# A change to a kernel

A Trainium2 kernel in raw Bass. Each change is traced through the code before it is run; then its result is given, and at the end why.

## The kernel

This version passes the check below.

~~~python
from contextlib import ExitStack
import concourse.bass as bass
from concourse import mybir
P = 128
G = 4
COL_TILES = 4
PAIRS_C = 4
PAIRS_G = COL_TILES * PAIRS_C
TILE = P // COL_TILES
GROUPS_B = 8
ROWS_G = P // GROUPS_B
PAIRS_B = GROUPS_B * PAIRS_G
RING = 8
HIDDEN = 6
BATCH = 4
ROWS_SP = 16
SP_FIELD = 21
TILES_SP = (1, 1, 2, 2)
PLACED = 2
SP_PLACE = 20
SP_FIRST = 13
LOOK = (11, 18)
LOOK_TILES = (4, 4)
CHUNKS = 7
CHUNK_ROWS = 14
PART_ROWS = CHUNKS * CHUNK_ROWS
STEPS = (slice(0, 4), slice(4, 7))
STEP_FIRST = 1
SPREAD = (1, 5)
FIRST_FIELDS = 13
def layout(n_fields, n_dense):
    at, cols = 0, {}
    for name, width in (("offset", n_fields), ("w", TILE), ("fin", GROUPS_B * TILE), ("d", 2 * TILE), ("bias_a", 1),
                        ("bias_s", 1), ("dense_w", n_dense), ("fin_b", 1), ("ident", P),
                        ("look_base", 1), ("look_row", CHUNK_ROWS)):
        cols[name] = slice(at, at + width)
        at += width
    return cols, at
def attention_fm(nc, dense, sparse, tables, params, sp_index, out):
    f32, i32 = mybir.dt.float32, mybir.dt.int32
    ALU, ACT, AX = mybir.AluOpType, mybir.ActivationFunctionType, mybir.AxisListType
    B, F = sparse.shape
    V, D = tables.shape[1:]
    N_DENSE = dense.shape[1]
    T = B // P
    QUADS = T // G
    PAIRS = F * (F - 1) // 2
    GROUPS = -(-PAIRS // PAIRS_G)
    BANKS = -(-GROUPS // GROUPS_B)
    FULL = BANKS - 1
    LAST = PAIRS - (GROUPS - 1) * PAIRS_G
    LAST_C = -(-LAST // COL_TILES)
    EARLY_PAIRS = FULL * PAIRS_B
    END_GROUPS = GROUPS - FULL * GROUPS_B
    WIDTH = (GROUPS - 1) * PAIRS_G + LAST_C * COL_TILES
    COPIES = F - 1
    LOOKS = len(LOOK)
    WHOLE = V // PART_ROWS
    REST = V - WHOLE * PART_ROWS
    assert WHOLE == P - 1 and 0 < REST and CHUNK_ROWS * D <= PAIRS_C * P
    LOOKED = [(n, g) for n in range(LOOKS) for g in range(G - LOOK_TILES[n], G)]
    LOOK_STEPS = len(LOOKED) * len(STEPS)
    def tiles_through_look(n):
        return sum(LOOK_TILES[:n + 1])
    def look_step(f):
        step = f - STEP_FIRST
        if 0 <= step < LOOK_STEPS:
            return *LOOKED[step // len(STEPS)], step % len(STEPS)
    def looked_tile(f):
        step = look_step(f - 1)
        if step and step[2] == len(STEPS) - 1:
            return step[:2]
    for n in range(LOOKS):
        assert STEP_FIRST + tiles_through_look(n) * len(STEPS) < LOOK[n]
    assert (LOOK[-1] - 1) * LOOK[-1] // 2 < (GROUPS_B + 2) * PAIRS_G
    def gathers_of(f):
        if f in LOOK:
            return G - LOOK_TILES[LOOK.index(f)]
        return G - PLACED if f == SP_FIELD else G
    PLACED_COLS = slice((G - PLACED) * D, G * D)
    assert FIRST_FIELDS <= SP_FIRST < SP_PLACE < SP_FIELD and len(TILES_SP) == QUADS and max(TILES_SP) <= PLACED
    assert G * D == P and B % (P * G) == 0 and RING < GROUPS and 1 < END_GROUPS
    pieces = []
    for f in range(F):
        a, end = f * (f - 1) // 2, f * (f + 1) // 2
        while a < end:
            b = min(end, (a // PAIRS_G + 1) * PAIRS_G)
            pieces.append((f, a, b))
            a = b
    PIECES = len(pieces)
    def pieces_before_field(f):
        return sum(1 for piece in pieces if piece[0] < f)
    def pieces_through_group(g):
        return sum(1 for piece in pieces if piece[1] < (g + 1) * PAIRS_G)
    def groups_of(f):
        first, end = f * (f - 1) // 2 // PAIRS_G, f * (f + 1) // 2 // PAIRS_G
        return list(range(first, GROUPS if f == F - 1 else end)) if f else []
    batch_ends = [gr for gr in range(GROUPS) if gr == GROUPS - 1 or
                  gr % BATCH == BATCH - 1 and gr < FULL * GROUPS_B or
                  gr == GROUPS - 4]
    assert groups_of(F - 1) == [GROUPS - 3, GROUPS - 2, GROUPS - 1] and groups_of(F - 2) == [GROUPS - 4]
    BATCHES = len(batch_ends)
    def batches_through_group(gr):
        return 1 + sum(1 for end in batch_ends if end < gr)
    def place(gr):
        return gr % BATCH * 2 + gr % GROUPS_B // BATCH
    EARLY_FIELD = 1 + next(f for f in range(F) if FULL * GROUPS_B in groups_of(f))
    assert EARLY_FIELD < F - 1
    def pairs_c(gr):
        return PAIRS_C if gr < GROUPS - 1 else LAST_C
    cols, _ = layout(F, N_DENSE)
    ctx = ExitStack()
    with ctx:
        def sb(name, shape, dt=f32):
            return ctx.enter_context(nc.sbuf_tensor(name, shape, dt))
        def psum(name, shape):
            return ctx.enter_context(nc.psum_tensor(name, shape, f32))
        def sem(name):
            return ctx.enter_context(nc.semaphore(name))
        par = sb("par", [P, params.shape[1]])
        ids = sb("ids", [P, T, F], i32)
        clamped = sb("clamped", [P, T, F])
        wrap = sb("wrap", [P, T, F])
        moved = sb("moved", [P, T, F])
        rows_first = sb("rows_first", [P, G, FIRST_FIELDS], i32)
        rows = sb("rows", [P, T, F], i32)
        emb = sb("emb", [P, F, G * D])
        emb_placed = sb("emb_placed", [P, QUADS, PLACED * D])
        sp_ids = sb("sp_ids", [T, P], i32)
        sp_clamped = sb("sp_clamped", [T, P])
        sp_wrap = sb("sp_wrap", [T, P])
        sp_rows = sb("sp_rows", [T, P], i32)
        look_table = sb("look_table", [P, LOOKS, CHUNKS, CHUNK_ROWS * D])
        look_id = sb("look_id", [P, LOOKS, T])
        look_part = sb("look_part", [P, LOOKS, T])
        look_chunk = sb("look_chunk", [P, LOOKS, T])
        look_i = sb("look_i", [P, LOOKS, T])
        look_now = sb("look_now", [P, LOOKS, G])
        look_mask = sb("look_mask", [P, LOOKS, T, CHUNK_ROWS])
        onehot = sb("onehot", [P, CHUNKS, G * P])
        look_masked = sb("look_masked", [P, D, CHUNK_ROWS])
        emb_t = sb("emb_t", [P, COPIES, P])
        ring = sb("ring", [P, RING, PAIRS_C, COL_TILES, P])
        hidden = sb("hidden", [P, HIDDEN, PAIRS_C * P])
        second_s = sb("second_s", [P, PAIRS_C * P])
        second_f = sb("second_f", [P, PAIRS_C * P])
        score = sb("score", [P, G, WIDTH])
        final = sb("final", [P, G, WIDTH])
        expd = sb("expd", [P, G, PAIRS])
        weighed = sb("weighed", [P, G, PAIRS])
        neg_max = sb("neg_max", [P, G])
        neg_max_early = sb("neg_max_early", [P, G])
        neg_max_late = sb("neg_max_late", [P, G])
        rise = sb("rise", [P, G])
        fade = sb("fade", [P, G])
        early = sb("early", [P, 2, G])
        late = sb("late", [P, 2, G])
        faded = sb("faded", [P, 2, G])
        total = sb("total", [P, 2, G])
        inv = sb("inv", [P, G])
        pooled = sb("pooled", [P, T])
        feats = sb("feats", [P, T, N_DENSE])
        feats_w = sb("feats_w", [P, T, N_DENSE])
        linear = sb("linear", [P, T])
        linear_b = sb("linear_b", [P, T])
        logit = sb("logit", [P, T])
        decay = sb("decay", [P, T])
        decay1 = sb("decay1", [P, T])
        prob = sb("prob", [P, T])
        turned = [psum(f"turned{i}", [P, PAIRS_C * P]) for i in range(2)]
        first = [psum(f"first{i}", [P, PAIRS_C * P]) for i in range(2)]
        sums_s = psum("sums_s", [P, PAIRS_C * P])
        sums_f = psum("sums_f", [P, PAIRS_C * P])
        back_s = psum("back_s", [P, PAIRS_C, P])
        back_f = psum("back_f", [P, PAIRS_C, P])
        looked_rows = back_s[:].rearrange("p c b -> p (c b)")[:, 0:CHUNK_ROWS * D]
        chunk_of = back_f[:].rearrange("p c b -> p (c b)")
        ids_in = sem("ids_in")
        offsets_in = sem("offsets_in")
        par_in = sem("par_in")
        feats_in = sem("feats_in")
        rows_steps = sem("rows_steps")
        rows_first_ready = sem("rows_first_ready")
        rows_ready = sem("rows_ready")
        sp_ids_in = sem("sp_ids_in")
        sp_steps = sem("sp_steps")
        sp_rows_ready = sem("sp_rows_ready")
        sp_gathered = sem("sp_gathered")
        sp_quads_ready = sem("sp_quads_ready")
        placed_gathered = sem("placed_gathered")
        placed = sem("placed")
        gathered = [sem(f"gathered{f}") for f in range(F)]
        transposed = sem("transposed")
        look_table_in = [sem(f"look_table_in{n}") for n in range(len(LOOK))]
        look_table_zero = sem("look_table_zero")
        look_id_steps = sem("look_id_steps")
        look_mask_made = sem("look_mask_made")
        look_now_made = sem("look_now_made")
        chunks_spread = sem("chunks_spread")
        onehot_made = sem("onehot_made")
        looked = sem("looked")
        look_masked_done = sem("look_masked_done")
        look_summed = sem("look_summed")
        emb_copied = sem("emb_copied")
        pieces_done = sem("pieces_done")
        first_done = sem("first_done")
        relu_done = sem("relu_done")
        scores_done = sem("scores_done")
        finals_done = sem("finals_done")
        second_s_done = sem("second_s_done")
        second_f_done = sem("second_f_done")
        second_f_end_done = sem("second_f_end_done")
        back_s_done = sem("back_s_done")
        back_f_done = sem("back_f_done")
        score_done = sem("score_done")
        score_end_done = sem("score_end_done")
        final_done = sem("final_done")
        early_max_done = sem("early_max_done")
        early_exp_done = sem("early_exp_done")
        early_num_done = sem("early_num_done")
        late_max_done = sem("late_max_done")
        max_done = sem("max_done")
        rise_done = sem("rise_done")
        fade_done = sem("fade_done")
        late_exp_done = sem("late_exp_done")
        late_num_done = sem("late_num_done")
        faded_done = sem("faded_done")
        total_done = sem("total_done")
        inv_done = sem("inv_done")
        pooled_done = sem("pooled_done")
        linear_steps = sem("linear_steps")
        logit_done = sem("logit_done")
        decay_done = sem("decay_done")
        decay1_done = sem("decay1_done")
        prob_done = sem("prob_done")
        stored = sem("stored")
        def scores_in_bank(places):
            return back_s[:].rearrange("p c (e g j) -> p e g c j", g=G, j=COL_TILES)[:, places]
        def finals_in_bank(places):
            return back_f[:].rearrange("p c (j e g) -> p e g c j", e=GROUPS_B, g=G)[:, places]
        every = slice(0, GROUPS_B)
        end_whole = slice(0, GROUPS_B, 2)
        end_last = slice(place(GROUPS - 1), place(GROUPS - 1) + 1)
        assert END_GROUPS == BATCH + 1
        def pairs_of(tile, gr, n):
            cut = tile[:, :, gr * PAIRS_G:(gr + n) * PAIRS_G]
            return cut.rearrange("p g (e c j) -> p e g c j", c=PAIRS_C, j=COL_TILES)
        block = ctx.enter_context(nc.Block())
        @block.sync
        def _(sp):
            sp.dma_start(ids[:], sparse.rearrange("(p t) f -> p t f", t=T)).then_inc(ids_in, 16)
            sp.dma_start(feats[:], dense.rearrange("(p t) n -> p t n", t=T)).then_inc(feats_in, 16)
            sp.dma_start(sp_ids[:], sp_index).then_inc(sp_ids_in, 16)
            sp.wait_ge(look_table_zero, 1)
            for n, f in enumerate(LOOK):
                if n:
                    sp.wait_ge(look_table_in[n - 1], 48)
                whole = tables[f, 0:WHOLE * PART_ROWS].rearrange("(p c i) d -> p c (i d)", p=WHOLE, c=CHUNKS)
                most = WHOLE // 16 * 16
                sp.dma_start(look_table[0:most, n], whole[0:most]).then_inc(look_table_in[n], 16)
                sp.dma_start(look_table[most:WHOLE, n], whole[most:]).then_inc(look_table_in[n], 16)
                rest = tables[f:f + 1, WHOLE * PART_ROWS:].rearrange("f i d -> f (i d)")
                sp.dma_start(look_table[WHOLE:, n].rearrange("p c e -> p (c e)")[:, 0:REST * D], rest
                             ).then_inc(look_table_in[n], 16)
            stacked = tables.rearrange("f v d -> (f v) d")
            sp.wait_ge(sp_rows_ready, 1)
            tiles = 0
            for q in range(QUADS):
                for i in range(PLACED - TILES_SP[q], PLACED):
                    t = q * G + G - PLACED + i
                    for p in range(0, P, ROWS_SP):
                        _, at = nc.values_load_multi_w_load_instructions(
                            sp_rows[t:t + 1, p:p + ROWS_SP], engines=(mybir.EngineType.SP,), min_val=0,
                            max_val=F * V - 1, skip_runtime_bounds_check_because="rows are clamped to their table")
                        for k in range(ROWS_SP):
                            sp.dma_start(emb_placed[p + k:p + k + 1, q, i * D:(i + 1) * D],
                                         stacked[bass.ds(at[k], 1), :]).then_inc(sp_gathered, 16)
                    tiles += 1
                    sp.wait_ge(sp_gathered, tiles * P * 16)
                sp.sem_inc(sp_quads_ready, 1)
            sp.wait_ge(prob_done, 1)
            sp.dma_start(out.rearrange("(p t) -> p t", t=T), prob[:]).then_inc(stored, 16)
            sp.wait_ge(stored, 16)
        @block.gpsimd
        def _(pool):
            stacked = tables.rearrange("f v d -> (f v) d")
            pool.wait_ge(rows_first_ready, 1)
            for q in range(QUADS):
                for f in range(F):
                    if q == 0 and f == FIRST_FIELDS:
                        pool.wait_ge(rows_ready, 1)
                    if q == 0 and f == SP_FIRST:
                        for n in range(QUADS):
                            for i in range(PLACED - TILES_SP[n]):
                                t = n * G + G - PLACED + i
                                pool.indirect_dma_start(
                                    emb_placed[:, n, i * D:(i + 1) * D], None, stacked,
                                    bass.IndirectOffsetOnAxis(ap=rows[:, t, SP_FIELD:SP_FIELD + 1], axis=0),
                                ).then_inc(placed_gathered, 16)
                    if q and gathers_of(f):
                        pool.wait_ge(transposed, (q - 1) * F + f + 1)
                    for g in range(gathers_of(f)):
                        if q == 0 and f < FIRST_FIELDS:
                            row = rows_first[:, g, f:f + 1]
                        else:
                            row = rows[:, q * G + g, f:f + 1]
                        pool.indirect_dma_start(
                            emb[:, f, g * D:(g + 1) * D], None, stacked, bass.IndirectOffsetOnAxis(ap=row, axis=0),
                        ).then_inc(gathered[f], 16)
        @block.tensor
        def _(pe):
            ident = par[:, cols["ident"]]
            w = par[:, cols["w"]]
            fin = par[:, cols["fin"]].rearrange("p (e r) -> p e r", e=GROUPS_B)
            d_sel = par[:, cols["d"]].rearrange("p (e r) -> p e r", e=2)
            pe.wait_ge(par_in, 16)
            with pe.Fori(0, QUADS) as q:
                def spread_chunks(n):
                    if n:
                        pe.wait_ge(onehot_made, q * (LOOKS * CHUNKS) + n * CHUNKS)
                    else:
                        pe.wait_ge(look_now_made, q + 1)
                    for g in range(G - LOOK_TILES[n], G):
                        number = look_now[:, n, g:g + 1].broadcast_to((P, P))
                        mm = nc.tensor.matmul(chunk_of[:, g * P:(g + 1) * P], number, ident, start=True, stop=True)
                    mm.then_inc(chunks_spread, 1)
                def look_up(n, g, part):
                    pe.wait_ge(look_table_in[n], 48)
                    pe.wait_ge(onehot_made, q * (LOOKS * CHUNKS) + n * CHUNKS + STEPS[part].stop)
                    if part == 0 and LOOKED.index((n, g)):
                        pe.wait_ge(look_masked_done, q * len(LOOKED) + LOOKED.index((n, g)))
                    for c in range(STEPS[part].start, STEPS[part].stop):
                        mm = nc.tensor.matmul(looked_rows, onehot[:, c, g * P:(g + 1) * P], look_table[:, n, c, :],
                                              start=c == 0, stop=c == CHUNKS - 1)
                    mm.then_inc(looked, 1)
                def beside(f):
                    if f in SPREAD:
                        spread_chunks(SPREAD.index(f))
                    if look_step(f):
                        look_up(*look_step(f))
                def transpose_step(f):
                    if f in LOOK:
                        pe.wait_ge(look_summed, q * len(LOOKED) + tiles_through_look(LOOK.index(f)))
                    if gathers_of(f):
                        pe.wait_ge(gathered[f], (q + 1) * (16 * gathers_of(f)))
                    if f == SP_FIELD:
                        pe.wait_ge(placed, q + 1)
                    if f >= 2:
                        pe.wait_ge(emb_copied, q * COPIES + (f - 1))
                    nc.tensor.transpose(turned[f % 2][:, 0:P], emb[:, f, :], ident).then_inc(transposed, 1)
                def first_products(gr):
                    pe.wait_ge(pieces_done, q * PIECES + pieces_through_group(gr))
                    if gr >= 2:
                        pe.wait_ge(relu_done, q * GROUPS + (gr - 1))
                    n = pairs_c(gr)
                    for j in range(COL_TILES):
                        mm = nc.tensor.matmul(first[gr % 2][j * TILE:(j + 1) * TILE, 0:n * P], w,
                                              ring[:, gr % RING, 0:n, j, :], start=True, stop=True)
                    mm.then_inc(first_done, 1)
                def final_products(gr):
                    n, e = gr // GROUPS_B, gr % GROUPS_B
                    if e == 0 and n:
                        pe.wait_ge(second_f_done, q * FULL + n)
                    row = fin[:, place(gr), :]
                    for j in range(COL_TILES):
                        mm = nc.tensor.matmul(sums_f[j * TILE:(j + 1) * TILE, 0:pairs_c(gr) * P], row,
                                              ring[:, gr % RING, 0:pairs_c(gr), j, :], start=e == 0,
                                              stop=e == GROUPS_B - 1 or gr >= GROUPS - 2, skip_group_check=True)
                    mm.then_inc(finals_done, 1)
                def score_products(batch):
                    first_gr, end = batch_ends[batch - 1] + 1 if batch else 0, batch_ends[batch]
                    n = first_gr // GROUPS_B
                    pe.wait_ge(relu_done, q * GROUPS + (end + 1))
                    if first_gr % GROUPS_B == 0 and n:
                        pe.wait_ge(second_s_done, q * BANKS + n)
                    for gr in range(first_gr, end + 1):
                        tile, half = place(gr) // 2, place(gr) % 2
                        cut = slice(0, pairs_c(gr) * P)
                        mm = nc.tensor.matmul(sums_s[tile * TILE:(tile + 1) * TILE, cut], d_sel[:, half, :],
                                              hidden[:, gr % HIDDEN, cut], start=half == 0,
                                              stop=half == 1 or gr >= FULL * GROUPS_B, skip_group_check=True)
                    mm.then_inc(scores_done, 1)
                def finals_back(n):
                    if n < FULL:
                        pe.wait_ge(second_f_done, q * FULL + (n + 1))
                    else:
                        pe.wait_ge(second_f_end_done, q + 1)
                    if n:
                        pe.wait_ge(final_done, q * BANKS + n)
                    for c in range(PAIRS_C):
                        mm = nc.tensor.transpose(back_f[:, c, :], second_f[:, c * P:(c + 1) * P], ident)
                    mm.then_inc(back_f_done, 1)
                def scores_back(n):
                    pe.wait_ge(second_s_done, q * BANKS + (n + 1))
                    if n:
                        pe.wait_ge(score_done, q * FULL + n)
                    for c in range(PAIRS_C):
                        mm = nc.tensor.transpose(back_s[:, c, :], second_s[:, c * P:(c + 1) * P], ident)
                    mm.then_inc(back_s_done, 1)
                transpose_step(0)
                transpose_step(1)
                for f in range(1, F - 1):
                    done = groups_of(f)
                    for gr in done:
                        if gr == done[-1] and f + 1 < F - 1:
                            transpose_step(f + 1)
                            beside(f)
                        first_products(gr)
                        if gr - 1 in batch_ends:
                            score_products(batch_ends.index(gr - 1))
                        final_products(gr)
                        if gr and gr % GROUPS_B == 0:
                            finals_back(gr // GROUPS_B - 1)
                            scores_back(gr // GROUPS_B - 1)
                    if not done:
                        transpose_step(f + 1)
                        beside(f)
                transpose_step(F - 1)
                score_products(BATCHES - 2)
                first_products(GROUPS - 3)
                final_products(GROUPS - 3)
                first_products(GROUPS - 2)
                first_products(GROUPS - 1)
                final_products(GROUPS - 2)
                score_products(BATCHES - 1)
                final_products(GROUPS - 1)
                scores_back(FULL)
                finals_back(FULL)
        @block.scalar
        def _(act):
            act.dma_start(par[:, cols["offset"]], params[:, cols["offset"]]).then_inc(offsets_in, 16)
            rest = slice(cols["offset"].stop, params.shape[1])
            act.dma_start(par[:, rest], params[:, rest]).then_inc(par_in, 16)
            act.wait_ge(par_in, 16)
            act.wait_ge(look_mask_made, 1)
            with act.Fori(0, QUADS) as q:
                def copy_step(f):
                    if f:
                        act.wait_ge(pieces_done, q * PIECES + pieces_before_field(f + 1))
                    else:
                        act.wait_ge(transposed, q * F + 1)
                    nc.scalar.activation(emb_t[:, f, :], turned[f % 2][:, 0:P], ACT.Copy).then_inc(emb_copied, 1)
                def relu_group(gr):
                    act.wait_ge(first_done, q * GROUPS + (gr + 1))
                    if gr >= HIDDEN:
                        act.wait_ge(scores_done, q * BATCHES + batches_through_group(gr - HIDDEN))
                    cut = slice(0, pairs_c(gr) * P)
                    nc.scalar.activation(hidden[:, gr % HIDDEN, cut], first[gr % 2][:, cut], ACT.Relu,
                                         bias=par[:, cols["bias_a"]]).then_inc(relu_done, 1)
                def copy_finals(n):
                    act.wait_ge(finals_done, q * GROUPS + (n + 1) * GROUPS_B)
                    if n:
                        act.wait_ge(back_f_done, q * BANKS + n)
                    nc.scalar.activation(second_f[:], sums_f[:], ACT.Copy).then_inc(second_f_done, 1)
                def copy_scores(n):
                    act.wait_ge(scores_done, q * BATCHES + batches_through_group(min((n + 1) * GROUPS_B, GROUPS) - 1))
                    if n:
                        act.wait_ge(back_s_done, q * BANKS + n)
                    nc.scalar.activation(second_s[:], sums_s[:], ACT.Identity,
                                         bias=par[:, cols["bias_s"]]).then_inc(second_s_done, 1)
                def finals_home(n):
                    act.wait_ge(back_f_done, q * BANKS + (n + 1))
                    whole = GROUPS_B if n < FULL else END_GROUPS - 1
                    mv = nc.scalar.activation(pairs_of(final, n * GROUPS_B, whole),
                                              finals_in_bank(every if n < FULL else end_whole), ACT.Copy)
                    if n == FULL:
                        end = final[:, :, (GROUPS - 1) * PAIRS_G:].rearrange("p g (c j) -> p g c j", j=COL_TILES)
                        mv = nc.scalar.activation(end, finals_in_bank(end_last)[:, 0, :, 0:LAST_C, :], ACT.Copy)
                    mv.then_inc(final_done, 1)
                def scores_home(n):
                    act.wait_ge(back_s_done, q * BANKS + (n + 1))
                    nc.scalar.activation(pairs_of(score, n * GROUPS_B, GROUPS_B), scores_in_bank(every),
                                         ACT.Copy).then_inc(score_done, 1)
                def exponentiate_early():
                    act.wait_ge(early_max_done, q + 1)
                    for g in range(G):
                        nc.scalar.activation(expd[:, g, 0:EARLY_PAIRS], score[:, g, 0:EARLY_PAIRS], ACT.Exp,
                                             bias=neg_max_early[:, g:g + 1],
                                             accum_out=early[:, 0, g:g + 1]).then_inc(early_exp_done, 1)
                def place_rows():
                    act.wait_ge(placed_gathered, (QUADS * PLACED - sum(TILES_SP)) * 16)
                    act.wait_ge(sp_quads_ready, q + 1)
                    of_quad = emb_placed[:].rearrange("p q d -> p (q d)")[:, bass.ds(q * (PLACED * D), PLACED * D)]
                    nc.scalar.activation(emb[:, SP_FIELD, PLACED_COLS], of_quad, ACT.Copy).then_inc(placed, 1)
                copy_step(0)
                nc.scalar.activation(look_now[:], look_chunk[:, :, bass.ds(q * G, G)], ACT.Copy
                                     ).then_inc(look_now_made, 1)
                for f in range(1, F):
                    if f == SP_PLACE:
                        place_rows()
                    done = groups_of(f)
                    for gr in done:
                        if gr == done[-1] and f < COPIES:
                            copy_step(f)
                        relu_group(gr)
                        if gr == done[-1] and f == EARLY_FIELD:
                            exponentiate_early()
                        if gr % GROUPS_B == GROUPS_B - 1:
                            copy_finals(gr // GROUPS_B)
                        if gr and gr % GROUPS_B == 0:
                            copy_scores(gr // GROUPS_B - 1)
                            finals_home(gr // GROUPS_B - 1)
                            scores_home(gr // GROUPS_B - 1)
                    if not done:
                        copy_step(f)
                copy_scores(FULL)
                finals_home(FULL)
                act.wait_ge(max_done, q + 1)
                for g in range(G):
                    nc.scalar.activation(expd[:, g, EARLY_PAIRS:], score[:, g, EARLY_PAIRS:PAIRS], ACT.Exp,
                                         bias=neg_max[:, g:g + 1],
                                         accum_out=late[:, 0, g:g + 1]).then_inc(late_exp_done, 1)
                    if g == 1:
                        act.wait_ge(rise_done, q + 1)
                        nc.scalar.activation(fade[:], rise[:], ACT.Exp).then_inc(fade_done, 1)
            act.wait_ge(logit_done, 1)
            nc.scalar.activation(decay[:], logit[:], ACT.Exp, scale=-1.0).then_inc(decay_done, 1)
        @block.vector
        def _(dve):
            nc.vector.memset(look_table[P - TILE:].rearrange("p n c e -> p n (c e)")[:, :, REST * D:], 0.0
                             ).then_inc(look_table_zero, 1)
            dve.wait_ge(ids_in, 16)
            dve.wait_ge(offsets_in, 16)
            made = 0
            for t, f, to, ready in ((G, FIRST_FIELDS, rows_first, rows_first_ready), (T, F, rows, rows_ready)):
                nc.vector.tensor_scalar(clamped[:, 0:t, 0:f], ids[:, 0:t, 0:f], float(-V), float(V - 1),
                                        ALU.max, ALU.min).then_inc(rows_steps, 1)
                dve.wait_ge(rows_steps, made + 1)
                nc.vector.tensor_scalar(wrap[:, 0:t, 0:f], clamped[:, 0:t, 0:f], 0.0, float(V),
                                        ALU.is_lt, ALU.mult).then_inc(rows_steps, 1)
                offset = par[:, cols["offset"]][:, 0:f].unsqueeze(1).broadcast_to((P, t, f))
                nc.vector.tensor_tensor(moved[:, 0:t, 0:f], clamped[:, 0:t, 0:f], offset, ALU.add).then_inc(rows_steps, 1)
                dve.wait_ge(rows_steps, made + 3)
                made += 3
                nc.vector.tensor_tensor(to[:], moved[:, 0:t, 0:f], wrap[:, 0:t, 0:f], ALU.add).then_inc(ready, 1)
                dve.wait_ge(ready, 1)
            for n, f in enumerate(LOOK):
                made = n * 4
                nc.vector.tensor_tensor(look_id[:, n, :], clamped[:, :, f], wrap[:, :, f], ALU.add
                                        ).then_inc(look_id_steps, 1)
                dve.wait_ge(look_id_steps, made + 1)
                nc.vector.tensor_scalar(look_part[:, n, :], look_id[:, n, :], 1.0 / CHUNK_ROWS,
                                        -0.5 * (CHUNK_ROWS - 1) / CHUNK_ROWS, ALU.mult, ALU.add
                                        ).then_inc(look_id_steps, 1)
                dve.wait_ge(look_id_steps, made + 2)
                nc.vector.tensor_scalar(look_chunk[:, n, :], look_part[:, n, :], 2.0 ** 23, -2.0 ** 23,
                                        ALU.add, ALU.add).then_inc(look_id_steps, 1)
                dve.wait_ge(look_id_steps, made + 3)
                nc.vector.scalar_tensor_tensor(look_i[:, n, :], look_chunk[:, n, :], float(-CHUNK_ROWS),
                                               look_id[:, n, :], ALU.mult, ALU.add).then_inc(look_id_steps, 1)
            dve.wait_ge(par_in, 16)
            dve.wait_ge(look_id_steps, 4 * LOOKS)
            rows_of = par[:, cols["look_row"]].unsqueeze(1).broadcast_to((P, LOOKS * T, CHUNK_ROWS))
            i_of = look_i[:].rearrange("p n t -> p (n t)").unsqueeze(2).broadcast_to((P, LOOKS * T, CHUNK_ROWS))
            nc.vector.tensor_tensor(look_mask[:].rearrange("p n t i -> p (n t) i"), rows_of, i_of, ALU.is_equal
                                    ).then_inc(look_mask_made, 1)
            dve.wait_ge(sp_ids_in, 16)
            nc.vector.tensor_scalar(sp_clamped[:], sp_ids[:], float(-V), float(V - 1), ALU.max, ALU.min
                                    ).then_inc(sp_steps, 1)
            dve.wait_ge(sp_steps, 1)
            nc.vector.tensor_scalar(sp_wrap[:], sp_clamped[:], 0.0, float(V), ALU.is_lt, ALU.mult).then_inc(sp_steps, 1)
            dve.wait_ge(sp_steps, 2)
            nc.vector.scalar_tensor_tensor(sp_rows[:], sp_clamped[:], float(SP_FIELD * V), sp_wrap[:], ALU.add, ALU.add
                                           ).then_inc(sp_rows_ready, 1)
            dve.wait_ge(feats_in, 16)
            dense_w = par[:, cols["dense_w"]].unsqueeze(1).broadcast_to((P, T, N_DENSE))
            nc.vector.tensor_tensor(feats_w[:], feats[:], dense_w, ALU.mult).then_inc(linear_steps, 1)
            dve.wait_ge(linear_steps, 1)
            nc.vector.tensor_reduce(linear[:], feats_w[:], AX.X, ALU.add).then_inc(linear_steps, 1)
            dve.wait_ge(linear_steps, 2)
            nc.vector.tensor_scalar(linear_b[:], linear[:], par[:, cols["fin_b"]], None, ALU.add).then_inc(linear_steps, 1)
            with dve.Fori(0, QUADS) as q:
                def make_onehots(n, part):
                    if part == 0:
                        dve.wait_ge(chunks_spread, q * LOOKS + (n + 1))
                    if n:
                        dve.wait_ge(looked, q * LOOK_STEPS + (tiles_through_look(n - 1) - 1) * len(STEPS) + (part + 1))
                    tiles = slice((G - LOOK_TILES[n]) * P, G * P)
                    for c in range(STEPS[part].start, STEPS[part].stop):
                        nc.vector.tensor_scalar(onehot[:, c, tiles], chunk_of[:, tiles], float(-c), par[:, cols["look_base"]],
                                                ALU.add, ALU.is_equal).then_inc(onehot_made, 1)
                def take_looked(n, g):
                    tile = LOOKED.index((n, g))
                    dve.wait_ge(looked, q * LOOK_STEPS + (tile + 1) * len(STEPS))
                    mask = look_mask[:, n, bass.ds(q * G + g, 1), :].broadcast_to((P, D, CHUNK_ROWS))
                    nc.vector.tensor_tensor(look_masked[:], looked_rows.rearrange("p (i d) -> p d i", d=D), mask,
                                            ALU.mult).then_inc(look_masked_done, 1)
                    dve.wait_ge(look_masked_done, q * len(LOOKED) + (tile + 1))
                    nc.vector.tensor_reduce(emb[:, LOOK[n], g * D:(g + 1) * D], look_masked[:], AX.X, ALU.add
                                            ).then_inc(look_summed, 1)
                def pair_products(f, a, b):
                    gr, at = a // PAIRS_G, a % PAIRS_G
                    i = a - f * (f - 1) // 2
                    n = b - a
                    if at == 0 and gr >= RING:
                        dve.wait_ge(finals_done, q * GROUPS + (gr - RING + 1))
                    slot = ring[:, gr % RING].rearrange("p c j b -> p (c j) b")
                    nc.vector.tensor_tensor(slot[:, at:at + n, :], emb_t[:, i:i + n, :],
                                            turned[f % 2][:, 0:P].unsqueeze(1).broadcast_to((P, n, P)),
                                            ALU.mult).then_inc(pieces_done, 1)
                for f in range(1, F):
                    dve.wait_ge(transposed, q * F + (f + 1))
                    dve.wait_ge(emb_copied, q * COPIES + f)
                    for field, a, b in pieces:
                        if field == f:
                            pair_products(f, a, b)
                    if looked_tile(f):
                        take_looked(*looked_tile(f))
                    for n in range(LOOKS):
                        for part in range(len(STEPS)):
                            if f == STEP_FIRST + sum(LOOK_TILES[:n]) * len(STEPS) + part - (1 if n else 0):
                                make_onehots(n, part)
                    if f == EARLY_FIELD:
                        dve.wait_ge(score_done, (q + 1) * FULL)
                        nc.vector.tensor_reduce(neg_max_early[:], score[:, :, 0:EARLY_PAIRS], AX.X, ALU.max,
                                                negate=True).then_inc(early_max_done, 1)
                dve.wait_ge(final_done, q * BANKS + FULL)
                for g in range(G):
                    dve.wait_ge(early_exp_done, q * G + (g + 1))
                    nc.vector.tensor_tensor_reduce(
                        out=weighed[:, g, 0:EARLY_PAIRS], in0=expd[:, g, 0:EARLY_PAIRS],
                        in1=final[:, g, 0:EARLY_PAIRS], scale=1.0, scalar=0.0, op0=ALU.mult, op1=ALU.add,
                        accum_out=early[:, 1, g:g + 1]).then_inc(early_num_done, 1)
                dve.wait_ge(finals_done, (q + 1) * GROUPS)
                dve.wait_ge(back_f_done, q * BANKS + FULL)
                nc.vector.tensor_copy(second_f[:], sums_f[:]).then_inc(second_f_end_done, 1)
                dve.wait_ge(back_s_done, (q + 1) * BANKS)
                nc.vector.tensor_copy(pairs_of(score, FULL * GROUPS_B, END_GROUPS - 1),
                                      scores_in_bank(end_whole))
                end = score[:, :, (GROUPS - 1) * PAIRS_G:].rearrange("p g (c j) -> p g c j", j=COL_TILES)
                nc.vector.tensor_copy(end, scores_in_bank(end_last)[:, 0, :, 0:LAST_C, :]
                                      ).then_inc(score_end_done, 1)
                dve.wait_ge(score_end_done, q + 1)
                nc.vector.tensor_reduce(neg_max_late[:], score[:, :, EARLY_PAIRS:PAIRS], AX.X, ALU.max,
                                        negate=True).then_inc(late_max_done, 1)
                dve.wait_ge(late_max_done, q + 1)
                nc.vector.tensor_tensor(neg_max[:], neg_max_early[:], neg_max_late[:], ALU.min).then_inc(max_done, 1)
                dve.wait_ge(max_done, q + 1)
                nc.vector.tensor_tensor(rise[:], neg_max[:], neg_max_early[:], ALU.subtract).then_inc(rise_done, 1)
                dve.wait_ge(final_done, (q + 1) * BANKS)
                for g in range(G):
                    dve.wait_ge(late_exp_done, q * G + (g + 1))
                    if g == G - 1:
                        dve.wait_ge(faded_done, q + 1)
                        nc.vector.tensor_tensor(total[:, 0], faded[:, 0], late[:, 0], ALU.add).then_inc(total_done, 1)
                    nc.vector.tensor_tensor_reduce(
                        out=weighed[:, g, EARLY_PAIRS:], in0=expd[:, g, EARLY_PAIRS:],
                        in1=final[:, g, EARLY_PAIRS:PAIRS], scale=1.0, scalar=0.0, op0=ALU.mult, op1=ALU.add,
                        accum_out=late[:, 1, g:g + 1]).then_inc(late_num_done, 1)
                    if g == 1:
                        dve.wait_ge(fade_done, q + 1)
                        dve.wait_ge(early_num_done, (q + 1) * G)
                        nc.vector.tensor_tensor(faded[:], early[:], fade[:].unsqueeze(1).broadcast_to((P, 2, G)),
                                                ALU.mult).then_inc(faded_done, 1)
                dve.wait_ge(total_done, q * 2 + 1)
                nc.vector.reciprocal(inv[:], total[:, 0]).then_inc(inv_done, 1)
                dve.wait_ge(late_num_done, (q + 1) * G)
                nc.vector.tensor_tensor(total[:, 1], faded[:, 1], late[:, 1], ALU.add).then_inc(total_done, 1)
                dve.wait_ge(total_done, (q + 1) * 2)
                dve.wait_ge(inv_done, q + 1)
                nc.vector.tensor_tensor(pooled[:, bass.ds(q * G, G)], total[:, 1], inv[:], ALU.mult).then_inc(pooled_done, 1)
            dve.wait_ge(pooled_done, QUADS)
            dve.wait_ge(linear_steps, 3)
            nc.vector.tensor_tensor(logit[:], pooled[:], linear_b[:], ALU.add).then_inc(logit_done, 1)
            dve.wait_ge(decay_done, 1)
            nc.vector.tensor_scalar(decay1[:], decay[:], 1.0, None, ALU.add).then_inc(decay1_done, 1)
            dve.wait_ge(decay1_done, 1)
            nc.vector.reciprocal(prob[:], decay1[:]).then_inc(prob_done, 1)
def lay_out_params(att_w, att_b, att_d, att_d_b, fin_w, fin_b, n_fields, vocab):
    import numpy as np
    D, H = att_w.shape
    n_dense = fin_w.shape[0] - D
    cols, width = layout(n_fields, n_dense)
    par = np.zeros((P, width), np.float32)
    par[:, cols["offset"]] = np.arange(n_fields) * vocab
    w = par[:, cols["w"]]
    fin = np.zeros((P, GROUPS_B, TILE), np.float32)
    d = np.zeros((P, 2, TILE), np.float32)
    bias_a = par[:, cols["bias_a"]]
    for g in range(G):
        w[g * D:(g + 1) * D, g * H:(g + 1) * H] = att_w
        for e in range(GROUPS_B):
            fin[g * D:(g + 1) * D, e, e * G + g] = fin_w[:D, 0]
        for j in range(COL_TILES):
            r = j * TILE + g * H
            bias_a[r:r + H, 0] = att_b
            for e in range(2):
                d[r:r + H, e, e * ROWS_G + g * COL_TILES + j] = att_d[:, 0]
    par[:, cols["fin"]] = fin.reshape(P, -1)
    par[:, cols["d"]] = d.reshape(P, -1)
    par[:, cols["bias_s"]] = att_d_b
    par[:, cols["dense_w"]] = fin_w[D:, 0]
    par[:, cols["fin_b"]] = fin_b
    par[:, cols["ident"]] = np.eye(P)
    par[:, cols["look_base"]] = (np.arange(P) * CHUNKS)[:, None]
    par[:, cols["look_row"]] = np.arange(CHUNK_ROWS)
    return par
def kernel(r_dense, r_sparse, L0_rec_embed_tables, L0_rec_att_w_w, L0_rec_att_w_b, L0_rec_att_d_w,
           L0_rec_att_d_b, L0_rec_fin_w, L0_rec_fin_b):
    import numpy as np
    import concourse.bacc as bacc
    from concourse.bass_utils import run_bass_kernel_spmd
    tables = np.ascontiguousarray(L0_rec_embed_tables)
    arrays = {
        "dense": np.ascontiguousarray(r_dense),
        "sparse": np.ascontiguousarray(r_sparse),
        "tables": tables,
        "params": lay_out_params(np.asarray(L0_rec_att_w_w), np.asarray(L0_rec_att_w_b), np.asarray(L0_rec_att_d_w),
                                 np.asarray(L0_rec_att_d_b), np.asarray(L0_rec_fin_w), np.asarray(L0_rec_fin_b),
                                 tables.shape[0], tables.shape[1]),
        "sp_index": np.ascontiguousarray(np.asarray(r_sparse)[:, SP_FIELD].reshape(P, -1).T),
    }
    nc = bacc.Bacc("TRN2", target_bir_lowering=False, num_devices=1)
    args = [nc.dram_tensor(name, a.shape, mybir.dt.from_np(a.dtype), kind="ExternalInput").ap()
            for name, a in arrays.items()]
    out = nc.dram_tensor("out", (arrays["dense"].shape[0],), mybir.dt.float32, kind="ExternalOutput").ap()
    attention_fm(nc, *args, out)
    return run_bass_kernel_spmd(nc, [arrays], core_ids=[0]).results[0]["out"]
~~~

## The check

Each version is built for the chip and then run in the instruction-level simulator with its race detector on. The run must end, and the outputs must be finite and agree with the reference within bounds. A version can fail by a data race, a semaphore race, a deadlock, NaN or inf, wrong values, a read of memory that it has not written, or a refusal by the build. The simulator fills memory that was never written with NaN and refuses most reads of bytes that still belong to an earlier tile.

## Change 1, to the kernel above

~~~diff
--- before.py
+++ after.py
@@ -27,7 +27,12 @@
 STEPS = (slice(0, 4), slice(4, 7))
 STEP_FIRST = 1
 SPREAD = (1, 5)
+WARM_COLS = 512
+WARM_HEAD = 7
+WARM_QUAD = 5
 FIRST_FIELDS = 13
+def warm_cols(f):
+    return 128 if f <= 10 or f >= 24 else 256 if f >= 17 else 0
 def layout(n_fields, n_dense):
     at, cols = 0, {}
     for name, width in (("offset", n_fields), ("w", TILE), ("fin", GROUPS_B * TILE), ("d", 2 * TILE), ("bias_a", 1),
@@ -314,6 +319,10 @@
             fin = par[:, cols["fin"]].rearrange("p (e r) -> p e r", e=GROUPS_B)
             d_sel = par[:, cols["d"]].rearrange("p (e r) -> p e r", e=2)
             pe.wait_ge(par_in, 16)
+            def keep_warm(bank, cols_of):
+                nc.tensor.matmul(bank[:, 0:cols_of], ident, par[:, 0:cols_of], start=True, stop=True)
+            for _ in range(WARM_HEAD):
+                keep_warm(first[0], WARM_COLS)
             with pe.Fori(0, QUADS) as q:
                 def spread_chunks(n):
                     if n:
@@ -339,14 +348,17 @@
                     if look_step(f):
                         look_up(*look_step(f))
                 def transpose_step(f):
+                    if f >= 2:
+                        pe.wait_ge(emb_copied, q * COPIES + (f - 1))
                     if f in LOOK:
                         pe.wait_ge(look_summed, q * len(LOOKED) + tiles_through_look(LOOK.index(f)))
-                    if gathers_of(f):
-                        pe.wait_ge(gathered[f], (q + 1) * (16 * gathers_of(f)))
+                    for g in range(gathers_of(f)):
+                        if warm_cols(f) or g == gathers_of(f) - 1:
+                            pe.wait_ge(gathered[f], q * (16 * gathers_of(f)) + 16 * (g + 1))
+                        if warm_cols(f) and g < gathers_of(f) - 1:
+                            keep_warm(turned[f % 2], warm_cols(f))
                     if f == SP_FIELD:
                         pe.wait_ge(placed, q + 1)
-                    if f >= 2:
-                        pe.wait_ge(emb_copied, q * COPIES + (f - 1))
                     nc.tensor.transpose(turned[f % 2][:, 0:P], emb[:, f, :], ident).then_inc(transposed, 1)
                 def first_products(gr):
                     pe.wait_ge(pieces_done, q * PIECES + pieces_through_group(gr))
@@ -399,6 +411,8 @@
                     mm.then_inc(back_s_done, 1)
                 transpose_step(0)
                 transpose_step(1)
+                for _ in range(WARM_QUAD):
+                    keep_warm(first[0], WARM_COLS)
                 for f in range(1, F - 1):
                     done = groups_of(f)
                     for gr in done:
~~~

### Trace

1. The diff, hunk by hunk.
- Hunk 1 adds `WARM_COLS = 512`, `WARM_HEAD = 7`, `WARM_QUAD = 5` and `warm_cols(f)`: 128 for f ≤ 10 or f ≥ 24, 256 for f = 17..23, 0 for f = 11..16.
- Hunk 2 adds `keep_warm`, a matmul of `ident` with `par[:, 0:cols_of]` into `bank[:, 0:cols_of]`, and issues 7 of them into `first[0]` before the loop.
- Hunk 3 moves the `emb_copied` wait to the top of `transpose_step`, replaces the one `gathered[f]` wait by a wait per gather, and puts `keep_warm(turned[f % 2], ...)` between those waits.
- Hunk 4 issues 5 `keep_warm(first[0], 512)` per quad, after `transpose_step(1)`.

2. Sizes. The input shapes are not printed. `TILES_SP` has 4 entries, so QUADS = 4 and T = 16; D = 32. The assert on `groups_of` fixes F. For F = 26: PAIRS = 325, GROUPS = 21, `groups_of(25)` = range(300//16 = 18, 21) = [18, 19, 20], `groups_of(24)` = range(17, 18) = [17]. Both match, with END_GROUPS = 21 − 16 = 5 = BATCH + 1. So F = 26 and COPIES = 25.

3. Are the `keep_warm` operands legal and written? The output is at most 512 fp32 columns, one bank, 128 partitions. `par` is wide enough: 26 + 32 + 256 + 64 + 1 + 1 + n_dense + 1 + 128 + 1 + 14 = 524 + n_dense columns. Two DMAs write it:
- `act.dma_start(par[:, cols["offset"]], ...).then_inc(offsets_in, 16)` writes columns 0:26.
- `act.dma_start(par[:, rest], ...).then_inc(par_in, 16)` writes columns 26 on.

TensorE waits only on `pe.wait_ge(par_in, 16)`. In the old code its operands were `ident`, `w`, `fin` and `d`, all at column 26 or beyond. The new operand `par[:, 0:512]` includes columns 0:26.

4. Does `par_in` cover the offsets DMA? The Trainium skill, "DMA: Bandwidth & Descriptors", states that completion is not FIFO per issuing engine and that the ordering an author has is the DMA's own completion semaphore. It also describes a strongly ordered semaphore write per SDMA engine, and both transfers span 128 partitions over 16 engines; its rule for authors remains that the same queue is no substitute for a wait. `offsets_in` is waited on by one line, `dve.wait_ge(offsets_in, 16)`. A chain through VectorE would serve, but the 7 head matmuls follow `pe.wait_ge(par_in, 16)` directly, with no other wait. The first head matmul, TensorE's first engine instruction, therefore reads `par[:, 0:26]` with no edge from the DMA that writes it. The pair is a DMA write and a TensorE read of the same SBUF bytes, unordered on every schedule. If the bytes have not landed, the read is of unwritten memory; the offsets DMA is issued first and is the smaller one (26 columns against about 500), so landed bytes with a missing edge are the likelier case.

The later `keep_warm` calls follow `gathered[0]`, which follows `rows_first_ready`, which follows `dve.wait_ge(offsets_in, 16)`. Only the head seven lack the edge.

5. The per-gather waits. GpSimd issues the gathers of a field back to back: `for g in range(gathers_of(f)): pool.indirect_dma_start(...).then_inc(gathered[f], 16)`, with no wait between them. For q = 0, f = 0, TensorE now waits for 16, 32, 48, 64. Four DMAs are in flight on `gathered[0]`. The same skill page warns that on a shared semaphore early engine completions of a later DMA can fill the count, so 16, 32 and 48 can be met by different increments. No data depends on those values, since only `keep_warm` follows, and the transpose still follows 64. The waits themselves are still ambiguous, which is a semaphore race.
- f = 11: `gathers_of` = 0, no wait, as before.
- f = 13: `warm_cols` = 0, one wait at q·64 + 64, equal to the old value.
- f = 21: 2 gathers, waits at q·32 + 16 (ambiguous) and q·32 + 32.
- q = 3, f = 25: waits at 208, 224, 240, 256; the last equals the old 4·64.

The first ambiguous wait, `gathered[0] >= 16`, comes after the head matmuls in TensorE's program, and after the ids DMA, four VectorE operations and the first gather.

6. `keep_warm(turned[f % 2])` against readers of field f − 2. For f ≥ 3 the moved wait `emb_copied >= q*25 + f − 1` covers `copy_step(f − 2)`, which waited on `pieces_done >= q*PIECES + pieces_before_field(f − 1)`, so VectorE's products of field f − 2 are finished too. For f = 2 it covers `copy_step(0)`; VectorE reads `turned[0]` first at field 2. The move to the top is what puts this wait ahead of the warm writes.

For f = 0 and 1 at q ≥ 1 there is no such wait. The readers are those of fields 24 (`turned[0]`) and 25 (`turned[1]`) of quad q − 1. `first_products(20)` waited on all PIECES of that quad, which closes VectorE's reads. `copy_step(24)` stands before `relu_group(17)` on ScalarE, and VectorE's `emb_copied >= q*25 + 25` at f = 25 precedes the last pieces. Both banks are free.

7. Warm write, then the transpose into the same `turned` columns. Both are TensorE matmuls; the Trainium skill, "PSUM — Partial Sum Buffer", states that matmuls start and complete in program order. The transpose replaces columns 0:128, the only ones read. The leftover in columns 128:256 has no reader.

8. `keep_warm(first[0])` per quad. The last reader of `first[0]` in quad q − 1 is `relu_group(20)`, as 20 % 2 = 0. `score_products(BATCHES - 1)` waits `relu_done >= q*21 + 21`, earlier in TensorE's program, so that read is complete. The next writer is `first_products(0)` with `start=True` on each of four quadrants over 512 columns, so the warm values are overwritten before `relu_group(0)` reads, behind `first_done`. At q = 0 the bank has no earlier reader.

9. Deadlock. Moving a wait among waits on one engine changes nothing unless a producer needs TensorE in between, and no TensorE instruction with an increment lies between them. All `gathered` values are reached. No space is added.

10. Weighing. Two faults stand. The head `keep_warm` read of `par[:, 0:26]` has no order to the `offsets_in` DMA, holds on every schedule and is TensorE's first instruction. The partial waits on `gathered[0]` are ambiguous too, but later in the same program. The data race should be met first. If the simulator treats the two ScalarE-queue DMAs as ordered, the semaphore race at `gathered[0] >= 16` would be reported next. The outputs are meant to stay right, so this is a tuning change. A data race is forecast.

Verdict before the run: it fails with a data race (chance of passing: 5 in 100).

### Result

The version failed with a semaphore race.

~~~text
SemaphoreRace: PE (I-6731) waits for semaphore $114 gathered0 >= 16, which can be met by Pool (I-5506) (incremented it to 16) and also by Pool (I-5515) (incremented it to 64): on hardware the wait may pass after either.
~~~

## Trying a fix

Step 5 found it: PE's wait gathered0 >= 16 ($114) can be met by Pool I-5506 or I-5515, which raises it to 64. Each gather of a warmed field needs its own semaphore; the head matmuls also need the offsets_in wait step 4 missed.

~~~diff
--- before.py
+++ after.py
@@ -195,5 +195,5 @@
         placed_gathered = sem("placed_gathered")
         placed = sem("placed")
-        gathered = [sem(f"gathered{f}") for f in range(F)]
+        gathered = [[sem(f"gathered{f}_{g}") for g in range(gathers_of(f) if warm_cols(f) else 1)] for f in range(F)]
         transposed = sem("transposed")
         look_table_in = [sem(f"look_table_in{n}") for n in range(len(LOOK))]
@@ -312,5 +312,5 @@
                         pool.indirect_dma_start(
                             emb[:, f, g * D:(g + 1) * D], None, stacked, bass.IndirectOffsetOnAxis(ap=row, axis=0),
-                        ).then_inc(gathered[f], 16)
+                        ).then_inc(gathered[f][g if warm_cols(f) else 0], 16)
         @block.tensor
         def _(pe):
@@ -320,4 +320,5 @@
             d_sel = par[:, cols["d"]].rearrange("p (e r) -> p e r", e=2)
             pe.wait_ge(par_in, 16)
+            pe.wait_ge(offsets_in, 16)
             def keep_warm(bank, cols_of):
                 nc.tensor.matmul(bank[:, 0:cols_of], ident, par[:, 0:cols_of], start=True, stop=True)
@@ -354,6 +355,8 @@
                         pe.wait_ge(look_summed, q * len(LOOKED) + tiles_through_look(LOOK.index(f)))
                     for g in range(gathers_of(f)):
-                        if warm_cols(f) or g == gathers_of(f) - 1:
-                            pe.wait_ge(gathered[f], q * (16 * gathers_of(f)) + 16 * (g + 1))
+                        if warm_cols(f):
+                            pe.wait_ge(gathered[f][g], (q + 1) * 16)
+                        elif g == gathers_of(f) - 1:
+                            pe.wait_ge(gathered[f][0], (q + 1) * (16 * gathers_of(f)))
                         if warm_cols(f) and g < gathers_of(f) - 1:
                             keep_warm(turned[f % 2], warm_cols(f))
~~~

Each warmed gather now has one increment per quad, and Pool issues the next only after the transpose that follows the wait; cold fields keep their full-count wait. The offsets_in wait orders the head reads. With F = 26 the gather semaphores grow from 26 to 80, about 139 named in all, under the 256 on the core, of which some are reserved. The main risk is a lower limit on allocation, then a fault that the first message hid. Chance of passing: 87 in 100.

The patched version passed the check.

The run confirms that the patch cures the ambiguous waits and keeps a wait per gather; it was not run on a chip. "Each gather of a warmed field needs its own semaphore" holds only for that pacing: fewer waits, each for a full count, would also do. "The head matmuls also need the offsets_in wait" is unproven and likely false: both `par` loads use the same 16 engines. That wait likely adds no order.

## Why change 1 failed

The rule is the message's: a wait that different increments can meet is refused. The Trainium skill, "DMA: Bandwidth & Descriptors", agrees on the hazard. Before the change the only wait was for the full count, with the next quad's gathers held by `pool.wait_ge(transposed, (q - 1) * F + f + 1)`. By the code only the checker objects: the partial waits gate only `keep_warm`, which reads `par`, and the transpose follows the full count.

The trace in hindsight. Step 5 found the reported wait and named it a semaphore race; its counts, and those of steps 2, 3, 6 and 8, recount correctly. Step 2's sentence that the assert on `groups_of` fixes F is too strong: F = 24 and F = 28 meet that assert too, and it is `assert END_GROUPS == BATCH + 1` that rules them out. Step 4 went wrong with "no edge" and "unordered on every schedule", and step 10 ranked that claim first.

Step 4 mentioned the strongly ordered semaphore write and dropped it untested. By the DMA page it cited, each engine's increment lands only after that engine's earlier writes; the warning on completion order concerns a later DMA on fewer engines. The code shows both `par` loads issued in order from ScalarE over 128 partitions, so on the same 16 engines, and `par_in` at 16 likely covers columns 0:26. That made the data race doubtful, while the 16/32/48 waits were ambiguous on the printed lines.

The failing run reported the later wait and not the head read. The patched version adds the `offsets_in` wait, so its pass does not show whether the head read needed it. The head results are never read in either case.

To carry over. When a change splits a full-count wait on a DMA semaphore into partial waits, count the DMAs in flight on that semaphore: a wait races when it leaves out an increment that is ordered neither after the wait nor after the increments that it counts, and the check refuses it even if only dummy work follows. Before ranking a missing wait on an earlier same-queue DMA above it, test whether the later DMA uses every engine that the earlier one uses.
